# A change to a kernel

A Trainium2 kernel in raw Bass. Each change is traced through the code before it is run; then its result is given, and at the end why.

## The inputs

The reference program's inputs, by name, type and shape:

~~~text
x: float32 [16, 96, 96, 96]
L0_conv_w_mask: float32 [512, 96]
L0_conv_w_i1: float32 [288, 105]
L0_conv_b_i1: float32 [288]
L0_conv_w_i2: float32 [96, 288]
L0_conv_b_i2: float32 [96]
L0_conv_w_l1: float32 [144, 96]
L0_conv_b_l1: float32 [144]
L0_conv_w_l2: float32 [288, 144]
L0_conv_b_l2: float32 [288]
L0_conv_w_conv: float32 [96, 32]
L0_ffn_W1: float32 [384, 96]
L0_ffn_b1: float32 [384]
L0_ffn_W2: float32 [96, 384]
L0_ffn_b2: float32 [96]
~~~

## The kernel

This version passes the check below. Parts that the changes do not touch are left out, as marked.

~~~python
from contextlib import ExitStack
import concourse.bass as bass
from concourse import mybir
ALU = mybir.AluOpType
ACT = mybir.ActivationFunctionType
AX_X = mybir.AxisListType.X
F32 = mybir.dt.float32
F32R = mybir.dt.float32r
F16 = mybir.dt.float16
F8 = mybir.dt.float8e5
I32 = mybir.dt.int32
U32 = mybir.dt.uint32
P = 128
C = 96
J = 9
V = 512
NH = 3
H1 = 144
HA = 112
HB = H1 - HA
CC = 32
HID = 384
JC = J * C
JP = J * P
JM = JC + J + 1
HALF = [(0, 5), (5, 9)]
GROUPS = [(0, 2), (2, 4), (4, 6), (6, 8), (8, 9)]
# ... lines 28 to 36 stand in the diff
    SLOTS = NT + STORE
    assert (NT - LEAD) % UNROLL == 0
    x_rows = x_pm.rearrange("t p (j c) -> (t p j) c", c=C)
    with ExitStack() as ctx:
        def sb(name, shape, dt=F32):
            return ctx.enter_context(nc.sbuf_tensor(name, shape, dt))
        def sem(name):
            return ctx.enter_context(nc.semaphore(name))
        proto_rows = nc.dram_tensor("proto_rows", [V, 2 * C], F32, kind="Internal").ap()
        y_ps = [ctx.enter_context(nc.psum_tensor(f"y_ps{b}", [P, 2, 512], F32)) for b in range(2)]
        bank = [ctx.enter_context(nc.psum_tensor(f"bank{b}", [P, 512], F32)) for b in range(4)]
        bank16 = [b.bitcast(F16) for b in bank]
        ident = sb("ident", [P, P])
        ident16 = sb("ident16", [P, P], F16)
        iota_j = sb("iota_j", [P, J])
        row_base = sb("row_base", [P, 1])
# ... lines 53 to 62 left out
        i2_b = sb("i2_b", [C, 1])
# ... lines 64 to 87 left out
        wtmp = sb("wtmp", [P, 4])
        wtmp2 = sb("wtmp2", [P, 4])
# ... lines 90 to 113 stand in the diff
        junk_rstd = sb("junk_rstd", [P, J])
        x_index = [sb(f"x_index{b}", [P, 1], U32) for b in range(2)]
# ... lines 116 to 130 stand in the diff
        hid = sb("hid", [C, NH * P])
        vcs = sb("vcs", [C + 1, P])
# ... lines 133 to 139 stand in the diff
        h16 = sb("h16", [P, NH, J, P + 8], F16)
        h8 = [sb(f"h8{b}", [P, NH, JP], F8) for b in range(2)]
        z16 = sb("z16", [P, JC], F16)
        zb = sb("zb", [P, JC], F16)
        o_pm = [sb(f"o_pm{b}", [P, JC]) for b in range(2)]
# ... lines 145 to 148 left out
        s_comb = sem("comb_copied")
        s_apart = sem("waits_apart")
# ... lines 151 to 157 stand in the diff
        s_yd = sem("y_drained")
        s_dve = sem("dve_step")
        s_xi = sem("x_index_ready")
        s_xg = [sem(f"xsel_gathered{b}") for b in range(2)]
        s_xn = sem("xn_ready")
        s_xnf = sem("xnt_filled")
        s_xnt = sem("xnt_ready")
        s_ys = sem("ysel_filled")
        s_wi = sem("w_index_ready")
        s_wg = [sem(f"wsel_gathered{b}") for b in range(2)]
        s_pr = sem("prod_ready")
        s_prd = sem("prod_used")
        s_mi = sem("mix_in_ready")
        s_mf = sem("mix_t_filled")
        s_mt = sem("mix_t_ready")
        s_i1 = sem("i1_filled")
        s_hid = sem("hid_ready")
        s_i2 = sem("i2_filled")
        s_vcs = sem("vcs_ready")
        s_l1 = sem("l1_filled")
        s_h1h = sem("h1h_ready")
        s_h1l = sem("h1l_ready")
# ... lines 180 to 199 stand in the diff
        s_o = sem("out_ready")
        s_os = [sem(f"out_stored{b}") for b in range(2)]
        block = ctx.enter_context(nc.Block())
        class Run:
            def __init__(self, eng):
                self.eng, self.ahead = eng, None
            def live(self, s, stage):
                return self.ahead is not None or 0 <= s - stage < NT
            def wait(self, sem, value, per_slot=1):
                if self.ahead is not None:
                    assert value > 0
                    self.eng.wait_ge(sem, self.ahead * int(per_slot * UNROLL) + value)
                elif value > 0:
                    self.eng.wait_ge(sem, value)
            def landed(self, sems, t):
                n = len(sems)
                self.wait(sems[t % n], 16 * (t // n + 1), 16 / n)
            def apart(self):
                self.eng.sem_inc(s_apart, 1)
            def tile(self, t):
                return t if self.ahead is None else self.ahead * UNROLL + t
# ... lines 221 to 236 left out
            def done(self, ins):
                ins.then_inc(s_dve, 1)
                self.n += 1
                return self.n
            def need(self, n):
                self.run.wait(s_dve, n, self.per_slot)
# ... lines 243 to 249 left out
        STEPS = 23
        @block.sync
        def _(sp):
# ... lines 253 to 256 left out
            ]:
                sp.dma_start(dst, src).then_inc(s_setup, 16)
            sp.wait_ge(s_pool0, 2)
            sp.dma_start(l1_w[0:C, 0, 0:HA], w_l1t[:, 0:HA]).then_inc(s_setup, 16)
            sp.dma_start(l1_w[C:C + 1, 0, 0:HA], b_l1[:, 0:HA]).then_inc(s_setup, 16)
            for i in range(3):
                sp.dma_start(l1_w[0:C, 1, HB * i:HB * (i + 1)], w_l1t[:, HA:]).then_inc(s_setup, 16)
                sp.dma_start(l1_w[C:C + 1, 1, HB * i:HB * (i + 1)], b_l1[:, HA:]).then_inc(s_setup, 16)
            sp.wait_ge(s_dve0, 1)
# ... lines 266 to 277 stand in the diff
                    sp.dma_start(out[run.tile(t)], o_pm[t % 2][:]).then_inc(s_os[t % 2], 16)
            run.slots(slot)
            for b in range(2):
                sp.wait_ge(s_os[b], 16 * (NT // 2))
            sp.wait_ge(s_tab, 16)
        @block.gpsimd
        def _(pool):
            done = [0]
            def step(ins):
                ins.then_inc(s_pool0, 1)
# ... lines 288 to 298 left out
            for b in range(2):
                step(pool.memset(mix_in[b][:, C + J:], 1.0))
                step(pool.memset(tq[b][:], 0.0))
            step(pool.memset(va[:], 1.0))
            step(pool.memset(vcs[C:C + 1, :], 1.0))
            assert done[0] == POOL0
# ... lines 305 to 325 stand in the diff
                    t = s - STORE
                    run.wait(s_z, 2 * (t + 1), 2)
                    run.wait(s_o, t)
                    pool.tensor_tensor(zb[:], z16[:], f2_b[:].rearrange("p j c -> p (j c)"),
                                       ALU.add).then_inc(s_zb, 1)
# ... lines 331 to 358 stand in the diff
                    run.wait(s_mi, t - 1)
                    run.wait(s_pr, t - 1)
                    run.apart()
# ... lines 362 to 378 stand in the diff
            run = Run(act)
            for dst, src in [
                (l2_w[:, :, 0:HA], w_l2.rearrange("(c j) k -> c j k", j=J)[:, :, 0:HA]),
                *[(l2_w[:, :, HA + 1 + HB * i:HA + 1 + HB * (i + 1)],
# ... lines 383 to 394 left out
            def ffn1_out(s, k):
                if run.live(s, FFN):
                    t = s - FFN
                    q, r = k // 3, k % 3
                    run.wait(s_f1, NC * t + k + 1, NC)
                    run.wait(s_h16, NH * (t - 1) + q + 1, NH)
                    act.copy(y16[:, q, r, 0:TOK], bank[0][:, 0:TOK]).then_inc(s_y16, 1)
            def hidden8(s, stage, q):
                if run.live(s, stage):
                    t = s - stage
                    run.wait(s_h16, NH * t + q + 1, NH)
                    run.wait(s_f2, 2 * (t - 1), 2)
                    run.apart()
                    act.activation(h8[t % 2][:, q, :].rearrange("p (j l) -> p j l", l=P), h16[:, q, :, 0:P], ACT.Copy,
                                   saturate=False).then_inc(s_h8, 1)
            def ffn2_out(s, n):
                if run.live(s, FFN2):
                    t = s - FFN2
                    j0, j1 = HALF[n]
                    run.wait(s_f2, 2 * t + n + 1, 2)
# ... lines 415 to 462 stand in the diff
                    l1 = bank[2][0:HA + 1, 0:2 * P].rearrange("c (k p) -> c k p", k=2)
# ... lines 464 to 498 stand in the diff
            run = Run(pe)
            pe.wait_ge(s_dve0, 1)
            pe.wait_ge(s_pool0, POOL_A)
            for q in range(4):
                pe.transpose(bank[q][0:C, 0:P], proto[:, q, C:2 * C], ident[:]).then_inc(s_pe0, 1)
# ... lines 504 to 526 left out
            def claim(b, sem, value, per_slot=1):
                old, v, rate = reader[b]
                if rate or run.ahead is None:
                    run.wait(old, v, rate)
                reader[b] = [sem, value, per_slot]
# ... lines 532 to 534 left out
            def match(s, j):
                if run.live(s, MATCH):
# ... lines 537 to 539 left out
                    if j == 0:
                        run.wait(s_xl, t + 1)
                    if j == GROUPS[g][0]:
                        run.wait(s_yd, n - 1, NG)
# ... lines 544 to 546 left out
                    pe.matmul(y, hi, proto_lo[:], start=False, stop=False)
                    last = pe.matmul(y, lo, proto_hi[:], start=False, stop=True)
# ... lines 549 to 559 stand in the diff
                    last.then_inc(s_tf, 1)
            def ffn1(s, k):
                if run.live(s, FFN):
                    t = s - FFN
                    q, r = k // 3, k % 3
                    claim(0, s_y16, NC * t + k + 1, NC)
                    if k == 0:
                        run.wait(s_tt, 2 * (t + 1), 2)
                    pe.matmul(bank[0][:, 0:TOK], f1_w[:, q * P:(q + 1) * P],
                              tqt[t % 2][:, r * TOK:(r + 1) * TOK], start=True, stop=True).then_inc(s_f1, 1)
            def ffn2(s, n):
                if run.live(s, FFN2):
# ... lines 572 to 578 stand in the diff
                            last = pe.matmul(bank[2 - n][:, (j - j0) * C:(j - j0 + 1) * C],
                                             h8[t % 2][:, q, j * P:(j + 1) * P], f2_w[:, q, :],
# ... lines 581 to 590 stand in the diff
                    for m, (a, w) in enumerate([
                            (h1h[:, 0, :], comb_hi[:, 0, c0:c1]), (h1h[:, 0, :], comb_lo[:, c0:c1]),
                            (h1l[:], comb_hi[:, 0, c0:c1]),
# ... lines 594 to 659 stand in the diff
        def _(dve):
            run = Run(dve)
            def rsqrt_seed(va, ra, u):
                yield dve.tensor_scalar(u.bitcast(I32), va.bitcast(I32), 1, None, ALU.logical_shift_right)
                yield dve.tensor_scalar(ra.bitcast(I32), u.bitcast(I32), -1.0, float(0x5F3759DF),
                                        ALU.mult, ALU.add)
# ... lines 666 to 726 left out
            steps = Steps(run, STEPS)
            steps.n = once[0]
            steps.kept["base"] = once[0]
            def best_of_512(s, g):
                t = s - MATCH
                n = NG * t + g
                j0, j1 = GROUPS[g]
                run.wait(s_y, n + 1, NG)
                return dve.tensor_reduce(best_y[t % 2][:, j0:j1], y_ps[n % 2][:, 0:j1 - j0, :], AX_X,
# ... lines 736 to 894 stand in the diff
def kernel(x, L0_conv_w_mask, L0_conv_w_i1, L0_conv_b_i1, L0_conv_w_i2, L0_conv_b_i2, L0_conv_w_l1,
           L0_conv_b_l1, L0_conv_w_l2, L0_conv_b_l2, L0_conv_w_conv, L0_ffn_W1, L0_ffn_b1, L0_ffn_W2,
# ... lines 897 to 925 left out
~~~

## The check

Each version is built for the chip and then run in the instruction-level simulator with its race detector on. The run must end, and the outputs must be finite and agree with the reference within bounds. A version can fail by a data race, a semaphore race, a deadlock, NaN or inf, wrong values, a read of memory that it has not written, or a refusal by the build. The simulator fills memory that was never written with NaN and refuses most reads of bytes that still belong to an earlier tile.

## Change 1, to the kernel above

~~~diff
--- before.py
+++ after.py
@@ -28,9 +28,10 @@
 NG = len(GROUPS)
 NC = 9
 TOK = JP // 3
-SPLIT, MATCH, PICK, MIX, MIX2, NORM, NORM2, TURN, FFN, FFN2, STORE = range(11)
-UNROLL = 6
-LEAD = 14
+LOAD, SPLIT, MATCH, SELECT, PICK, MIX, INPUT, HIDDEN, CONV, NORM, FFN, FFN2, STORE = range(13)
+RING = 8
+UNROLL = 8
+LEAD = 16
 def build(nc, x_cm, x_pm, w_mask, w_i1t, b_i1, w_i2t, b_i2, w_l1t, b_l1, w_l2, b_l2, w_convt,
           w_1t, b_1, w_2t, b_2, out):
     NT = x_cm.shape[0]
@@ -90,24 +91,25 @@
         xc = [sb(f"xc{b}", [C, JP]) for b in range(2)]
         xh = [sb(f"xh{b}", [C, JP], F32R) for b in range(2)]
         xl = [sb(f"xl{b}", [C, JP], F32R) for b in range(2)]
-        xp = [sb(f"xp{b}", [P, JC]) for b in range(6)]
+        xp = [sb(f"xp{b}", [P, JC]) for b in range(RING)]
         best_y = [sb(f"best_y{b}", [P, J]) for b in range(2)]
         stats = [sb(f"stats{b}", [P, J, 6]) for b in range(2)]
         m_dif = sb("m_dif", [P, J])
         m_sq = sb("m_sq", [P, J])
         m_two = sb("m_two", [P, J])
-        mean2_x = [sb(f"mean2_x{b}", [P, J]) for b in range(6)]
-        mean_t = sb("mean_t", [P, J])
+        mean2_x = [sb(f"mean2_x{b}", [P, J]) for b in range(RING)]
+        neg_mean = [sb(f"neg_mean{b}", [P, J]) for b in range(2)]
         sq_t = sb("sq_t", [P, J])
         sq_junk = sb("sq_junk", [P, JC])
+        norm_b = sb("norm_b", [P, J])
         va = sb("va", [P, 3 * J])
-        ra = [sb(f"ra{b}", [P, 3 * J]) for b in range(3)]
+        ra = [sb(f"ra{b}", [P, 3 * J]) for b in range(RING)]
         r_t = sb("r_t", [P, 3 * J])
         r_u = sb("r_u", [P, 3 * J])
         r_v = sb("r_v", [P, 3 * J])
         r1 = sb("r1", [P, 3 * J])
         cosj = sb("cosj", [P, J])
-        top = [sb(f"top{b}", [P, 8]) for b in range(3)]
+        top = [sb(f"top{b}", [P, 8]) for b in range(4)]
         top_j = sb("top_j", [P, 8], U32)
         one_j = sb("one_j", [P, J])
         junk_mean = sb("junk_mean", [P, J])
@@ -116,15 +118,14 @@
         sel_mean = [sb(f"sel_mean{b}", [P, 1]) for b in range(2)]
         sel_rstd = [sb(f"sel_rstd{b}", [P, 1]) for b in range(2)]
         xsel = [sb(f"xsel{b}", [P, C]) for b in range(2)]
-        xn = [sb(f"xn{b}", [P, C]) for b in range(2)]
+        xn = [sb(f"xn{b}", [P, C]) for b in range(4)]
         xnt = sb("xnt", [C, P])
         top_v = sb("top_v", [P, 8])
         w_index = [sb(f"w_index{b}", [P, 8], U32) for b in range(2)]
         wsel = [sb(f"wsel{b}", [P, 2 * C]) for b in range(2)]
         prod = sb("prod", [P, JC])
-        t_dev = [sb(f"t_dev{b}", [P, JC]) for b in range(2)]
         simraw = sb("simraw", [P, J])
-        rest = sb("rest", [P, 1])
+        rest = [sb(f"rest{b}", [P, 1]) for b in range(2)]
         wterm = sb("wterm", [P, C])
         mix_in = [sb(f"mix_in{b}", [P, C + J + 1]) for b in range(2)]
         mix_t = sb("mix_t", [C + J + 1, P])
@@ -133,7 +134,7 @@
         h1f = sb("h1f", [HA + 1, 2, P])
         h1h = sb("h1h", [HA + 1, 2, P], F32R)
         h1l = sb("h1l", [HA + 1, P], F32R)
-        t_pm = [sb(f"t_pm{b}", [P, JC]) for b in range(6)]
+        t_pm = [sb(f"t_pm{b}", [P, JC]) for b in range(RING)]
         tq = [sb(f"tq{b}", [P, JC], F16) for b in range(2)]
         tqt = [sb(f"tqt{b}", [C, JP], F16) for b in range(2)]
         y16 = sb("y16", [P, NH, 3, TOK + 8], F16)
@@ -151,7 +152,7 @@
         s_pe0 = sem("pe_constants")
         s_tab = sem("proto_rows_stored")
         s_xc = [sem(f"xc_loaded{b}") for b in range(2)]
-        s_xp = [sem(f"xp_loaded{b}") for b in range(6)]
+        s_xp = [sem(f"xp_loaded{b}") for b in range(RING)]
         s_xh = sem("xh_ready")
         s_xl = sem("xl_ready")
         s_y = sem("y_filled")
@@ -180,20 +181,21 @@
         s_h1s = sem("h1h_low_part_ready")
         s_cv = sem("conv_filled")
         s_t = sem("t_ready")
-        s_mean = sem("mean_t_ready")
+        s_mean = sem("neg_mean_ready")
         s_sq = sem("sq_t_ready")
         s_va = sem("sq_t_used")
         s_rest = sem("rest_ready")
         s_wt = sem("wterm_ready")
         s_rt = sem("root_ready")
-        s_dev = sem("t_dev_ready")
         s_tq = sem("tq_ready")
+        s_nb = sem("norm_b_ready")
         s_tf = sem("tqt_filled")
         s_tt = sem("tqt_ready")
         s_f1 = sem("ffn1_filled")
         s_y16 = sem("y16_ready")
         s_h16 = sem("h16_ready")
         s_h8 = sem("h8_ready")
+        s_h8p = sem("h8_middle_ready")
         s_f2 = sem("ffn2_filled")
         s_z = sem("z16_ready")
         s_zb = sem("zb_ready")
@@ -266,12 +268,15 @@
             sp.dma_start(proto_rows.rearrange("(p q) c -> p q c", q=4), proto[:]).then_inc(s_tab, 16)
             run = Run(sp)
             def slot(s):
+                if run.live(s, LOAD):
+                    t = s
+                    run.wait(s_xh, t - 1)
+                    run.wait(s_xl, t - 1)
+                    sp.dma_start(xc[t % 2][:], x_cm[run.tile(t)]).then_inc(s_xc[t % 2], 16)
                 if run.live(s, SPLIT):
-                    run.wait(s_xh, s - 1)
-                    run.wait(s_xl, s - 1)
-                    sp.dma_start(xc[s % 2][:], x_cm[run.tile(s)]).then_inc(s_xc[s % 2], 16)
-                    run.wait(s_t, 2 * (s - 5), 2)
-                    sp.dma_start(xp[s % 6][:], x_pm[run.tile(s)]).then_inc(s_xp[s % 6], 16)
+                    t = s - SPLIT
+                    run.wait(s_t, 2 * (t - RING + 1), 2)
+                    sp.dma_start(xp[t % RING][:], x_pm[run.tile(t)]).then_inc(s_xp[t % RING], 16)
                 if run.live(s, STORE):
                     t = s - STORE
                     run.wait(s_o, t + 1)
@@ -305,21 +310,30 @@
             pool.wait_ge(s_tab, 16)
             run = Run(pool)
             def slot(s):
-                if run.live(s, PICK):
-                    t = s - PICK
+                if run.live(s, SELECT):
+                    t = s - SELECT
                     run.wait(s_xi, t + 1)
                     run.wait(s_xn, t - 1)
                     run.apart()
                     pool.indirect_dma_start(
                         out=xsel[t % 2][:], out_offset=None, in_=x_rows,
                         in_offset=bass.IndirectOffsetOnAxis(ap=x_index[t % 2][:, 0:1], axis=0)).then_inc(s_xg[t % 2], 16)
+                if run.live(s, MATCH) or run.live(s, NORM):
+                    run.wait(s_rt, s - MATCH + 1)
+                if run.live(s, FFN2):
+                    t = s - FFN2
+                    run.wait(s_h16, NH * t + 2, NH)
+                    run.wait(s_f2, 2 * (t - 1), 2)
+                    run.apart()
+                    pool.tensor_copy(h8[t % 2][:, 1, :].rearrange("p (j l) -> p j l", l=P), h16[:, 1, :, 0:P],
+                                     saturate=False).then_inc(s_h8p, 1)
                 if run.live(s, MIX):
                     t = s - MIX
                     run.landed(s_wg, t)
                     run.wait(s_prd, t)
                     pool.tensor_tensor(
                         prod[:].rearrange("p (j c) -> p j c", c=C),
-                        xp[t % 6][:].rearrange("p (j c) -> p j c", c=C),
+                        xp[t % RING][:].rearrange("p (j c) -> p j c", c=C),
                         wsel[t % 2][:, C:2 * C].unsqueeze(1).to_broadcast([P, J, C]),
                         ALU.mult).then_inc(s_pr, 1)
                 if run.live(s, STORE):
@@ -331,28 +345,19 @@
                     run.wait(s_zb, t + 1)
                     run.wait(s_t, 2 * (t + 1), 2)
                     run.landed(s_os, t - 2)
-                    pool.tensor_tensor(o_pm[t % 2][:], t_pm[t % 6][:], zb[:], ALU.add).then_inc(s_o, 1)
-                if run.live(s, NORM):
-                    t = s - NORM
-                    run.wait(s_mean, t + 1)
-                    run.wait(s_t, 2 * (t + 1), 2)
-                    run.wait(s_tq, t - 1)
-                    pool.tensor_tensor(
-                        t_dev[t % 2][:].rearrange("p (j c) -> p j c", c=C),
-                        t_pm[t % 6][:].rearrange("p (j c) -> p j c", c=C),
-                        mean_t[:].unsqueeze(2).to_broadcast([P, J, C]), ALU.subtract).then_inc(s_dev, 1)
-                if run.live(s, MIX2):
-                    t = s - MIX2
-                    run.wait(s_h1h, t + 1)
-                    run.wait(s_cv, 2 * t, 2)
-                    pool.tensor_tensor(h1l[:], h1f[:, 0, :], h1h[:, 0, :].bitcast(F32), ALU.subtract).then_inc(s_h1l, 1)
+                    pool.tensor_tensor(o_pm[t % 2][:], t_pm[t % RING][:], zb[:], ALU.add).then_inc(s_o, 1)
                 if run.live(s, SPLIT):
-                    t = s
+                    t = s - SPLIT
                     run.landed(s_xc, t)
                     run.wait(s_xh, t + 1)
                     run.wait(s_y, NG * (t - 1), NG)
                     pool.tensor_tensor(xl[t % 2][:], xc[t % 2][:], xh[t % 2][:].bitcast(F32),
                                        ALU.subtract).then_inc(s_xl, 1)
+                if run.live(s, HIDDEN):
+                    t = s - HIDDEN
+                    run.wait(s_h1h, t + 1)
+                    run.wait(s_cv, 2 * t, 2)
+                    pool.tensor_tensor(h1l[:], h1f[:, 0, :], h1h[:, 0, :].bitcast(F32), ALU.subtract).then_inc(s_h1l, 1)
                 if run.live(s, PICK):
                     t = s - PICK
                     run.wait(s_wi, t + 1)
@@ -362,17 +367,6 @@
                     pool.indirect_dma_start(
                         out=wsel[t % 2][:], out_offset=None, in_=proto_rows,
                         in_offset=bass.IndirectOffsetOnAxis(ap=w_index[t % 2][:, 0:1], axis=0)).then_inc(s_wg[t % 2], 16)
-                if run.live(s, NORM2):
-                    t = s - NORM2
-                    run.wait(s_rt, s)
-                    run.wait(s_dev, t + 1)
-                    run.wait(s_tf, 2 * (t - 1), 2)
-                    run.apart()
-                    pool.tensor_tensor(
-                        tq[t % 2][:].bitcast(F8).rearrange("p (j c b) -> p j c b", j=J, b=2)[:, :, :, 1],
-                        t_dev[t % 2][:].rearrange("p (j c) -> p j c", c=C),
-                        ra[(s - MATCH) % 3][:, 2 * J:3 * J].unsqueeze(2).to_broadcast([P, J, C]), ALU.mult,
-                        saturate=False).then_inc(s_tq, 1)
             run.slots(slot)
         @block.scalar
         def _(act):
@@ -415,48 +409,68 @@
                     run.wait(s_zb, t)
                     act.copy(z16[:, j0 * C:j1 * C], bank[2 - n][:, 0:(j1 - j0) * C]).then_inc(s_z, 1)
             def turned(s, n):
-                if run.live(s, TURN):
-                    t = s - TURN
+                if run.live(s, NORM):
+                    t = s - NORM
                     j0, j1 = HALF[n]
                     run.wait(s_tf, 2 * t + n + 1, 2)
                     run.wait(s_f1, NC * (t - 1), NC)
                     act.copy(tqt[t % 2][:, j0 * P:j1 * P], bank16[3 - n][0:C, 0:(j1 - j0) * P]).then_inc(s_tt, 1)
             def squares(s, js):
+                if run.live(s, CONV):
+                    t = s - CONV
+                    for j in js:
+                        if j == 0:
+                            run.wait(s_t, 2 * (t + 1), 2)
+                            run.wait(s_mean, t + 1)
+                            run.wait(s_va, t)
+                            run.apart()
+                        ins = act.activation(sq_junk[:, j * C:(j + 1) * C], t_pm[t % RING][:, j * C:(j + 1) * C],
+                                             ACT.Square, bias=neg_mean[t % 2][:, j:j + 1], accum_out=sq_t[:, j:j + 1])
+                    if js[-1] == J - 1:
+                        ins.then_inc(s_sq, 1)
+            def normed(s, js):
                 if run.live(s, NORM):
                     t = s - NORM
+                    q = tq[t % 2][:].bitcast(F8).rearrange("p (j c b) -> p j c b", j=J, b=2)
                     for j in js:
                         if j == 0:
-                            run.wait(s_dev, t + 1)
-                            run.wait(s_va, t)
-                        ins = act.activation(sq_junk[:, j * C:(j + 1) * C], t_dev[t % 2][:, j * C:(j + 1) * C],
-                                             ACT.Square, accum_out=sq_t[:, j:j + 1])
-                    if js[-1] == J - 1:
-                        ins.then_inc(s_sq, 1)
+                            run.wait(s_nb, t + 1)
+                            run.wait(s_tf, 2 * (t - 1), 2)
+                            run.apart()
+                        ins = act.activation(q[:, j, :, 1], t_pm[t % RING][:, j * C:(j + 1) * C], ACT.Identity,
+                                             bias=norm_b[:, j:j + 1],
+                                             scale=ra[(s - MATCH) % RING][:, 2 * J + j:2 * J + j + 1], saturate=False)
+                    ins.then_inc(s_tq, 1)
             def slot(s):
                 ffn1_out(s, 0)
-                hidden8(s, FFN2, 1)
+                if run.live(s, HIDDEN):
+                    t = s - HIDDEN
+                    run.wait(s_i2, t + 1)
+                    run.wait(s_l1, t)
+                    act.activation(vcs[0:C, :], bank[1][0:C, 0:P], ACT.Tanh, bias=i2_b[:, 0:1]).then_inc(s_vcs, 1)
                 ffn1_out(s, 1)
+                if run.live(s, PICK):
+                    t = s - PICK
+                    run.wait(s_xnf, t + 1)
+                    run.wait(s_ys, t)
+                    act.copy(xnt[:], bank[1][0:C, 0:P]).then_inc(s_xnt, 1)
+                normed(s, range(0, 5))
+                hidden8(s, FFN2, 2)
+                ffn1_out(s, 2)
+                normed(s, range(5, 9))
+                if run.live(s, INPUT):
+                    t = s - INPUT
+                    run.wait(s_mf, t + 1)
+                    run.wait(s_i2, t)
+                    act.copy(mix_t[:], bank[1][0:C + J + 1, 0:P]).then_inc(s_mt, 1)
                 if run.live(s, SPLIT):
-                    t = s
+                    t = s - SPLIT
                     run.landed(s_xc, t)
                     run.wait(s_y, NG * (t - 1), NG)
                     act.copy(xh[t % 2][:], xc[t % 2][:]).then_inc(s_xh, 1)
-                if run.live(s, MIX2):
-                    t = s - MIX2
-                    run.wait(s_i2, t + 1)
-                    run.wait(s_l1, t)
-                    act.activation(vcs[0:C, :], bank[1][0:C, 0:P], ACT.Tanh, bias=i2_b[:, 0:1]).then_inc(s_vcs, 1)
-                ffn1_out(s, 2)
-                hidden8(s, FFN2, 2)
                 ffn1_out(s, 3)
-                if run.live(s, MIX):
-                    t = s - MIX
-                    run.landed(s_wg, t)
-                    run.wait(s_rest, t + 1)
-                    run.wait(s_mi, t)
-                    act.activation(wterm[:], wsel[t % 2][:, 0:C], ACT.Copy, scale=rest[:, 0:1]).then_inc(s_wt, 1)
-                if run.live(s, MIX2):
-                    t = s - MIX2
+                if run.live(s, HIDDEN):
+                    t = s - HIDDEN
                     run.wait(s_l1, t + 1)
                     run.wait(s_h1l, t)
                     run.wait(s_h1s, t)
@@ -464,35 +478,30 @@
                     act.activation(h1f[:], l1, ACT.Relu)
                     run.wait(s_cv, 2 * t, 2)
                     act.activation(h1h[:], l1, ACT.Relu).then_inc(s_h1h, 1)
-                if run.live(s, PICK):
-                    t = s - PICK
-                    run.wait(s_xnf, t + 1)
-                    run.wait(s_ys, t)
-                    act.copy(xnt[:], bank[1][0:C, 0:P]).then_inc(s_xnt, 1)
-                turned(s, 0)
-                ffn1_out(s, 4)
                 if run.live(s, MIX):
                     t = s - MIX
-                    run.wait(s_mf, t + 1)
-                    run.wait(s_i2, t)
-                    act.copy(mix_t[:], bank[1][0:C + J + 1, 0:P]).then_inc(s_mt, 1)
-                turned(s, 1)
-                ffn1_out(s, 5)
-                hidden8(s, FFN, 0)
-                squares(s, range(0, 2))
-                if run.live(s, MIX):
-                    t = s - MIX
+                    run.landed(s_wg, t)
+                    run.wait(s_rest, t + 1)
+                    run.wait(s_mi, t)
+                    act.activation(wterm[:], wsel[t % 2][:, 0:C], ACT.Copy, scale=rest[t % 2][:, 0:1]).then_inc(s_wt, 1)
+                ffn1_out(s, 4)
+                turned(s, 0)
+                if run.live(s, INPUT):
+                    t = s - INPUT
                     run.wait(s_i1, t + 1)
                     run.wait(s_i2, t)
                     act.activation(hid[:], bank[1][0:C, 0:NH * P], ACT.Relu).then_inc(s_hid, 1)
+                turned(s, 1)
+                ffn1_out(s, 5)
+                squares(s, range(0, 3))
+                ffn2_out(s, 0)
                 ffn1_out(s, 6)
-                squares(s, range(2, 5))
-                ffn2_out(s, 0)
+                hidden8(s, FFN, 0)
+                squares(s, range(3, 5))
+                ffn2_out(s, 1)
                 ffn1_out(s, 7)
-                squares(s, range(5, 7))
-                ffn2_out(s, 1)
+                squares(s, range(5, 9))
                 ffn1_out(s, 8)
-                squares(s, range(7, 9))
             run.slots(slot)
         @block.tensor
         def _(pe):
@@ -549,11 +558,11 @@
                     if j == GROUPS[g][1] - 1:
                         last.then_inc(s_y, 1)
             def turn(s, n):
-                if run.live(s, TURN):
-                    t = s - TURN
+                if run.live(s, NORM):
+                    t = s - NORM
                     j0, j1 = HALF[n]
                     claim(3 - n, s_tt, 2 * t + n + 1, 2)
-                    run.wait(s_tq, t + 1)
+                    run.wait(s_tq, 2 * t + n + 1, 2)
                     for j in range(j0, j1):
                         last = pe.transpose(bank16[3 - n][0:C, (j - j0) * P:(j - j0 + 1) * P],
                                             tq[t % 2][:, j * C:(j + 1) * C], ident16[:])
@@ -572,7 +581,8 @@
                     t = s - FFN2
                     j0, j1 = HALF[n]
                     claim(2 - n, s_z, 2 * t + n + 1, 2)
-                    run.wait(s_h8, NH * (t + 1), NH)
+                    run.wait(s_h8, 2 * (t + 1), 2)
+                    run.wait(s_h8p, t + 1)
                     run.apart()
                     for j in range(j0, j1):
                         for q in range(NH):
@@ -581,10 +591,10 @@
                                              start=(q == 0), stop=(q == NH - 1))
                     last.then_inc(s_f2, 1)
             def conv(s, n):
-                if run.live(s, NORM):
-                    t = s - NORM
+                if run.live(s, CONV):
+                    t = s - CONV
                     j0, j1 = HALF[n]
-                    claim(2 + n, s_t, 2 * t + n + 1, 2)
+                    claim(2 + n, *((s_t, 2 * t + 1, 2) if n == 0 else (s_mean, t + 1, 1)))
                     run.wait(s_h1l, t + 1)
                     run.wait(s_h1s, t + 1)
                     c0, c1 = (0, j1 * C) if n == 0 else (j0 * C, JM)
@@ -594,66 +604,82 @@
                             (h1h[0:3 * HB, 1, :], comb_hi[0:3 * HB, 1, c0:c1])]):
                         last = pe.matmul(bank[2 + n][:, 0:c1 - c0], a, w, start=(m == 0), stop=(m == 3))
                     last.then_inc(s_cv, 1)
-            def slot(s):
-                pick, mix, mix2 = (run.live(s, z) for z in (PICK, MIX, MIX2))
-                K, X, B = s - PICK, s - MIX, s - MIX2
-                match(s, 0)
-                conv(s, 0)
-                ffn1(s, 0)
-                match(s, 1)
-                conv(s, 1)
-                ffn1(s, 1)
-                match(s, 2)
-                if mix2:
-                    claim(1, s_vcs, B + 1)
-                    run.wait(s_hid, B + 1)
+            def hidden2(s):
+                if run.live(s, HIDDEN):
+                    t = s - HIDDEN
+                    claim(1, s_vcs, t + 1)
+                    run.wait(s_hid, t + 1)
                     pe.matmul(bank[1][0:C, 0:P], lin_w[:], mix_t[:], start=True, stop=False)
                     for q in range(NH):
                         last = pe.matmul(bank[1][0:C, 0:P], relu_w[:, q, :], hid[:, q * P:(q + 1) * P],
                                          start=False, stop=(q == NH - 1))
                     last.then_inc(s_i2, 1)
-                ffn1(s, 2)
-                match(s, 3)
-                ffn1(s, 3)
-                match(s, 4)
-                if mix2:
-                    claim(2, s_h1h, B + 1)
-                    run.wait(s_vcs, B + 1)
+            def layer1(s):
+                if run.live(s, HIDDEN):
+                    t = s - HIDDEN
+                    claim(2, s_h1h, t + 1)
+                    run.wait(s_vcs, t + 1)
                     for k in range(2):
                         last = pe.matmul(bank[2][0:HA + 1, k * P:(k + 1) * P], l1_w[:, k, :], vcs[:],
                                          start=True, stop=True)
                     last.then_inc(s_l1, 1)
-                if pick:
-                    claim(1, s_xnt, K + 1)
-                    run.wait(s_xn, K + 1)
-                    pe.transpose(bank[1][0:C, 0:P], xn[K % 2][:], ident[:]).then_inc(s_xnf, 1)
-                turn(s, 0)
-                ffn1(s, 4)
-                match(s, 5)
-                if mix:
-                    claim(1, s_mt, X + 1)
-                    run.wait(s_mi, X + 1)
-                    pe.transpose(bank[1][0:C + J + 1, 0:P], mix_in[X % 2][:], ident[:]).then_inc(s_mf, 1)
-                turn(s, 1)
-                ffn1(s, 5)
-                match(s, 6)
-                if pick:
-                    claim(3, s_wi, K + 1)
-                    run.wait(s_xnt, K + 1)
+            def turn_x(s):
+                if run.live(s, PICK):
+                    t = s - PICK
+                    claim(1, s_xnt, t + 1)
+                    run.wait(s_xn, t + 1)
+                    pe.transpose(bank[1][0:C, 0:P], xn[t % 4][:], ident[:]).then_inc(s_xnf, 1)
+            def pick(s):
+                if run.live(s, PICK):
+                    t = s - PICK
+                    claim(3, s_wi, t + 1)
+                    run.wait(s_xnt, t + 1)
                     pe.matmul(bank[3][:], xnt[:], proto_t[:], start=True, stop=True).then_inc(s_ys, 1)
-                if mix:
-                    claim(1, s_hid, X + 1)
-                    run.wait(s_mt, X + 1)
+            def turn_mix(s):
+                if run.live(s, INPUT):
+                    t = s - INPUT
+                    claim(1, s_mt, t + 1)
+                    run.wait(s_mi, t + 1)
+                    pe.transpose(bank[1][0:C + J + 1, 0:P], mix_in[t % 2][:], ident[:]).then_inc(s_mf, 1)
+            def hidden1(s):
+                if run.live(s, INPUT):
+                    t = s - INPUT
+                    claim(1, s_hid, t + 1)
+                    run.wait(s_mt, t + 1)
                     for q in range(NH):
                         last = pe.matmul(bank[1][0:C, q * P:(q + 1) * P], i1_w[:, q * C:(q + 1) * C], mix_t[:],
                                          start=True, stop=True)
                     last.then_inc(s_i1, 1)
+            def slot(s):
+                match(s, 0)
+                ffn1(s, 0)
+                hidden2(s)
+                match(s, 1)
+                ffn1(s, 1)
+                turn_x(s)
+                conv(s, 0)
+                match(s, 2)
+                ffn1(s, 2)
+                turn_mix(s)
+                conv(s, 1)
+                layer1(s)
+                match(s, 3)
+                ffn1(s, 3)
+                turn(s, 0)
+                match(s, 4)
+                ffn1(s, 4)
+                hidden1(s)
+                pick(s)
+                turn(s, 1)
+                match(s, 5)
+                ffn1(s, 5)
+                match(s, 6)
+                ffn2(s, 0)
                 ffn1(s, 6)
                 match(s, 7)
-                ffn2(s, 0)
+                ffn2(s, 1)
                 ffn1(s, 7)
                 match(s, 8)
-                ffn2(s, 1)
                 ffn1(s, 8)
             run.slots(slot, skip)
         @block.vector
@@ -736,159 +762,165 @@
                                          ALU.max).then_inc(s_yd, 1)
             def x_stats(s, js):
                 if run.live(s, SPLIT):
+                    t = s - SPLIT
                     for j in js:
                         if j == 0:
-                            run.landed(s_xp, s)
-                        ins = dve.bn_stats(stats[(s + 1) % 2][:, j, :], xp[s % 6][:, j * C:(j + 1) * C])
+                            run.landed(s_xp, t)
+                        ins = dve.bn_stats(stats[t % 2][:, j, :], xp[t % RING][:, j * C:(j + 1) * C])
                     if js[-1] == J - 1:
                         steps.kept["x"] = steps.done(ins)
             def ffn_bias(s, stage, q):
                 if run.live(s, stage):
                     t = s - stage
                     run.wait(s_y16, NC * t + 3 * (q + 1), NC)
+                    if q == 1:
+                        run.wait(s_h8p, t)
                     dve.tensor_scalar(h16[:, q, :, 0:P], y16[:, q, :, 0:TOK], f1_b[:, q:q + 1], 0.0, ALU.add,
                                       ALU.max).then_inc(s_h16, 1)
+            def residual(s, n):
+                if run.live(s, CONV):
+                    t = s - CONV
+                    j0, j1 = HALF[n]
+                    run.wait(s_cv, 2 * t + n + 1, 2)
+                    dve.tensor_tensor(t_pm[t % RING][:, j0 * C:j1 * C], bank[2 + n][:, 0:(j1 - j0) * C],
+                                      xp[t % RING][:, j0 * C:j1 * C], ALU.add).then_inc(s_t, 1)
             def slot(s):
-                M, K, X, N, N2 = s - MATCH, s - PICK, s - MIX, s - NORM, s - NORM2
-                match, pick, mix, norm, norm2 = (run.live(s, z) for z in (MATCH, PICK, MIX, NORM, NORM2))
-                some = match or norm2
-                r, st = ra[M % 3], stats[s % 2]
+                M, S, K, X, I, N, N2 = (s - z for z in (MATCH, SELECT, PICK, MIX, INPUT, CONV, NORM))
+                match, select, pick, mix, inp, conv, norm = (
+                    run.live(s, z) for z in (MATCH, SELECT, PICK, MIX, INPUT, CONV, NORM))
+                some = match or norm
+                r, st = ra[M % RING], stats[M % 2]
                 begin = steps.n
-                def residual(n):
-                    if norm:
-                        j0, j1 = HALF[n]
-                        run.wait(s_cv, 2 * N + n + 1, 2)
-                        dve.tensor_tensor(t_pm[N % 6][:, j0 * C:j1 * C], bank[2 + n][:, 0:(j1 - j0) * C],
-                                          xp[N % 6][:, j0 * C:j1 * C], ALU.add).then_inc(s_t, 1)
-                def root(k):
-                    if not some:
-                        return d_va
-                    steps.need(d_va)
-                    if k == 6:
-                        dve.scalar_tensor_tensor(r[:], r_u[:], 5.0, r1[:], ALU.add, ALU.mult).then_inc(s_rt, 1)
-                        return d_va
-                    return steps.done([
-                        lambda: dve.tensor_tensor(r_t[:], r[:], r[:], ALU.mult),
-                        lambda: dve.scalar_tensor_tensor(r_u[:], r_t[:], -0.5 * 0.375, va[:], ALU.mult, ALU.mult),
-                        lambda: dve.scalar_tensor_tensor(r1[:], r_u[:], 1.5 * 0.375, r[:], ALU.add, ALU.mult),
-                        lambda: dve.tensor_tensor(r_t[:], r1[:], r1[:], ALU.mult),
-                        lambda: dve.scalar_tensor_tensor(r_v[:], r_t[:], 1 / 0.375 ** 2, va[:], ALU.mult, ALU.mult),
-                        lambda: dve.scalar_tensor_tensor(r_u[:], r_v[:], -10.0 / 3, r_v[:], ALU.add, ALU.mult),
-                    ][k]())
-                d_x, d_va = steps.kept.get("x"), None
-                if norm2:
-                    run.wait(s_sq, N2 + 1)
-                    dve.tensor_scalar(va[:, 2 * J:], sq_t[:], 1.0 / C, 1e-5, ALU.mult, ALU.add).then_inc(s_va, 1)
-                residual(0)
+                if select:
+                    rs = ra[S % RING]
+                    run.wait(s_rt, S + 1)
+                    run.wait(s_yd, NG * (S + 1), NG)
+                    d = steps.done(dve.tensor_tensor(cosj[:], best_y[S % 2][:], rs[:, 0:J], ALU.mult))
+                if conv:
+                    run.wait(s_h1h, N + 1)
+                    dve.tensor_tensor(h1h[0:HB, 1, :], h1f[0:HB, 1, :], h1h[0:HB, 1, :].bitcast(F32),
+                                      ALU.subtract).then_inc(s_h1s, 1)
+                if select:
+                    steps.need(d)
+                    run.apart()
+                    d = steps.done(dve.max(top[S % 4][:], cosj[:]))
                 if match:
-                    if s == MATCH:
-                        steps.need(d_x)
-                    steps.done(dve.tensor_tensor(mean2_x[M % 6][:], st[:, :, 1], st[:, :, 4], ALU.add))
-                    steps.done(dve.tensor_tensor(m_dif[:], st[:, :, 1], st[:, :, 4], ALU.subtract))
+                    steps.need(steps.kept["x"])
+                    d_dif = steps.done(dve.tensor_tensor(m_dif[:], st[:, :, 1], st[:, :, 4], ALU.subtract))
                     d_two = steps.done(dve.tensor_tensor(m_two[:], st[:, :, 2], st[:, :, 5], ALU.add))
-                ffn_bias(s, FFN2, 2)
+                if select:
+                    steps.need(d)
+                    run.apart()
+                    d = steps.done(dve.max_index(top_j[:], top[S % 4][:], cosj[:]))
                 if match:
-                    steps.need(d_two)
+                    steps.need(d_dif)
                     d_sq = steps.done(dve.scalar_tensor_tensor(m_sq[:], m_dif[:], C / 4.0, m_dif[:], ALU.mult, ALU.mult))
-                if norm:
-                    run.wait(s_cv, 2 * N + 2, 2)
-                    dve.scalar_tensor_tensor(mean_t[:], mean2_x[N % 6][:], 0.5,
-                                             bank[3][:, JC - HALF[1][0] * C:JC - HALF[1][0] * C + J],
-                                             ALU.mult, ALU.add).then_inc(s_mean, 1)
-                residual(1)
+                if inp:
+                    steps.need(steps.kept["sim"])
+                    dve.tensor_tensor(mix_in[I % 2][:, C:C + J], simraw[:], ra[I % RING][:, 0:J],
+                                      ALU.mult).then_inc(s_prd, 1)
+                if select:
+                    steps.need(d)
+                    dve.tensor_tensor(x_index[S % 2][:], top_j[:, 0:1], row_base[:], ALU.add).then_inc(s_xi, 1)
                 if match:
                     steps.need(d_sq)
                     d_m2 = steps.done(dve.tensor_tensor(va[:, 0:J], m_two[:], m_sq[:], ALU.add))
-                    best_of_512(s, 0)
+                if inp:
+                    run.wait(s_wt, I + 1)
+                    dve.scalar_tensor_tensor(mix_in[I % 2][:, 0:C], xn[I % 4][:], top[I % 4][:, 0:1], wterm[:],
+                                             ALU.mult, ALU.add).then_inc(s_mi, 1)
+                if norm:
+                    run.wait(s_sq, N2 + 1)
+                    dve.tensor_scalar(va[:, 2 * J:], sq_t[:], 1.0 / C, 1e-5, ALU.mult, ALU.add).then_inc(s_va, 1)
+                if match:
                     steps.need(d_m2)
                     d_va = steps.done(dve.tensor_scalar(va[:, J:2 * J], va[:, 0:J], 1.0 / C, 1e-6, ALU.mult, ALU.add))
-                elif norm2:
-                    d_va = steps.n
                 if pick:
                     run.landed(s_xg, K)
-                    if not match:
-                        steps.need(steps.kept["sel"])
-                    dve.tensor_scalar(xn[K % 2][:], xsel[K % 2][:], sel_mean[K % 2][:, 0:1], sel_rstd[K % 2][:, 0:1],
+                    steps.need(steps.kept["sel"])
+                    dve.tensor_scalar(xn[K % 4][:], xsel[K % 2][:], sel_mean[K % 2][:, 0:1], sel_rstd[K % 2][:, 0:1],
                                       ALU.subtract, ALU.mult).then_inc(s_xn, 1)
+                if select:
+                    d_one = steps.done(dve.tensor_scalar(one_j[:], iota_j[:], top_j[:, 0:1], None, ALU.is_equal))
+                seed = rsqrt_seed(va[:], r[:], r_t[:])
                 if some:
-                    seed = rsqrt_seed(va[:], r[:], r_t[:])
-                    steps.need(d_va)
-                    if not match:
+                    if match:
+                        steps.need(d_va)
+                    if norm:
                         run.wait(s_va, N2 + 1)
                     d_va = steps.done(next(seed))
-                if mix:
-                    dve.tensor_scalar(rest[:], top[X % 3][:, 0:1], -1.0, 1.0, ALU.mult, ALU.add).then_inc(s_rest, 1)
-                    run.wait(s_pr, X + 1)
-                    d_sim = steps.done(dve.tensor_reduce(simraw[:], prod[:].rearrange("p (j c) -> p j c", c=C),
-                                                         AX_X, ALU.add))
+                if select:
+                    steps.need(d_one)
+                    dve.tensor_tensor_reduce(junk_mean[:], one_j[:], mean2_x[S % RING][:], 0.5, 0.0, ALU.mult, ALU.add,
+                                             sel_mean[S % 2][:])
                 if some:
                     steps.need(d_va)
                     d_va = steps.done(next(seed))
-                d_va = root(0)
+                if select:
+                    steps.kept["sel"] = steps.done(dve.tensor_tensor_reduce(
+                        junk_rstd[:], one_j[:], rs[:, J:2 * J], 1.0, 0.0, ALU.mult, ALU.add, sel_rstd[S % 2][:]))
+                if some:
+                    steps.need(d_va)
+                    d_va = steps.done(dve.tensor_tensor(r_t[:], r[:], r[:], ALU.mult))
+                if select:
+                    steps.done(dve.tensor_scalar(row_base[:], row_base[:], float(JP), None, ALU.add))
+                if some:
+                    steps.need(d_va)
+                    d_va = steps.done(dve.scalar_tensor_tensor(r_u[:], r_t[:], -0.5 * 0.375, va[:], ALU.mult, ALU.mult))
                 if mix:
-                    dve.tensor_tensor(mix_in[X % 2][:, C:C + J], simraw[:], ra[X % 3][:, 0:J],
-                                      ALU.mult).then_inc(s_prd, 1)
-                    run.wait(s_wt, X + 1)
-                    dve.scalar_tensor_tensor(mix_in[X % 2][:, 0:C], xn[X % 2][:], top[X % 3][:, 0:1], wterm[:],
-                                             ALU.mult, ALU.add).then_inc(s_mi, 1)
-                d_va = root(1)
+                    dve.tensor_scalar(rest[X % 2][:], top[X % 4][:, 0:1], -1.0, 1.0, ALU.mult, ALU.add).then_inc(s_rest, 1)
+                if some:
+                    steps.need(d_va)
+                    d_va = steps.done(dve.scalar_tensor_tensor(r1[:], r_u[:], 1.5 * 0.375, r[:], ALU.add, ALU.mult))
+                if match:
+                    steps.done(dve.tensor_tensor(mean2_x[M % RING][:], st[:, :, 1], st[:, :, 4], ALU.add))
+                if some:
+                    steps.need(d_va)
+                    d_va = steps.done(dve.tensor_tensor(r_t[:], r1[:], r1[:], ALU.mult))
+                    steps.need(d_va)
+                    d_va = steps.done(dve.scalar_tensor_tensor(r_v[:], r_t[:], 1 / 0.375 ** 2, va[:], ALU.mult, ALU.mult))
+                    steps.need(d_va)
+                    d_va = steps.done(dve.scalar_tensor_tensor(r_u[:], r_v[:], -10.0 / 3, r_v[:], ALU.add, ALU.mult))
+                    steps.need(d_va)
+                    dve.scalar_tensor_tensor(r[:], r_u[:], 5.0, r1[:], ALU.add, ALU.mult).then_inc(s_rt, 1)
+                if norm:
+                    run.wait(s_rt, s - MATCH + 1)
+                    run.wait(s_tq, 2 * N2, 2)
+                    dve.tensor_tensor(norm_b[:], neg_mean[N2 % 2][:], r[:, 2 * J:], ALU.mult).then_inc(s_nb, 1)
+                ffn_bias(s, FFN2, 2)
+                if match:
+                    best_of_512(s, 0)
+                residual(s, 0)
                 if match:
                     best_of_512(s, 1)
-                d_va = root(2)
-                ffn_bias(s, FFN, 0)
-                d_va = root(3)
-                x_stats(s, [0])
-                d_va = root(4)
+                residual(s, 1)
+                if conv:
+                    dve.scalar_tensor_tensor(neg_mean[N % 2][:], mean2_x[N % RING][:], -0.5,
+                                             bank[3][:, JC - HALF[1][0] * C:JC - HALF[1][0] * C + J],
+                                             ALU.mult, ALU.subtract).then_inc(s_mean, 1)
+                x_stats(s, [0, 1, 2])
                 if match:
                     best_of_512(s, 2)
-                d_va = root(5)
-                x_stats(s, [1])
-                d_va = root(6)
-                x_stats(s, [2, 3])
-                if run.live(s, MIX2):
-                    run.wait(s_h1h, s - MIX2 + 1)
-                    dve.tensor_tensor(h1h[0:HB, 1, :], h1f[0:HB, 1, :], h1h[0:HB, 1, :].bitcast(F32),
-                                      ALU.subtract).then_inc(s_h1s, 1)
+                ffn_bias(s, FFN, 0)
                 if pick:
                     run.wait(s_ys, K + 1)
                     run.apart()
                     d_top = steps.done(dve.max(top_v[:], bank[3][:]))
-                if match:
-                    best_of_512(s, 3)
+                x_stats(s, [3])
                 if pick:
                     steps.need(d_top)
                     run.apart()
                     dve.max_index(w_index[K % 2][:], top_v[:], bank[3][:]).then_inc(s_wi, 1)
-                x_stats(s, [4])
+                if match:
+                    best_of_512(s, 3)
+                x_stats(s, [4, 5, 6, 7, 8])
+                ffn_bias(s, FFN, 1)
+                if mix:
+                    run.wait(s_pr, X + 1)
+                    steps.kept["sim"] = steps.done(dve.tensor_reduce(
+                        simraw[:], prod[:].rearrange("p (j c) -> p j c", c=C), AX_X, ALU.add))
                 if match:
                     best_of_512(s, 4)
-                x_stats(s, [5])
-                if match:
-                    if not pick:
-                        run.wait(s_rt, s)
-                    run.wait(s_yd, NG * (M + 1), NG)
-                    d = steps.done(dve.tensor_tensor(cosj[:], best_y[M % 2][:], r[:, 0:J], ALU.mult))
-                ffn_bias(s, FFN, 1)
-                if match:
-                    steps.need(d)
-                    run.apart()
-                    d = steps.done(dve.max(top[M % 3][:], cosj[:]))
-                x_stats(s, [6, 7])
-                if match:
-                    steps.need(d)
-                    run.apart()
-                    d = steps.done(dve.max_index(top_j[:], top[M % 3][:], cosj[:]))
-                x_stats(s, [8])
-                if match:
-                    steps.need(d)
-                    dve.tensor_tensor(x_index[M % 2][:], top_j[:, 0:1], row_base[:], ALU.add).then_inc(s_xi, 1)
-                    d = steps.done(dve.tensor_scalar(one_j[:], iota_j[:], top_j[:, 0:1], None, ALU.is_equal))
-                    steps.kept["base"] = steps.done(dve.tensor_scalar(row_base[:], row_base[:], float(JP), None, ALU.add))
-                    steps.need(d)
-                    dve.tensor_tensor_reduce(junk_mean[:], one_j[:], mean2_x[M % 6][:], 0.5, 0.0, ALU.mult, ALU.add,
-                                             sel_mean[M % 2][:])
-                    steps.kept["sel"] = steps.done(dve.tensor_tensor_reduce(
-                        junk_rstd[:], one_j[:], r[:, J:2 * J], 1.0, 0.0, ALU.mult, ALU.add, sel_rstd[M % 2][:]))
                 if run.ahead is not None:
                     assert steps.n - begin == STEPS, steps.n - begin
             run.slots(slot, steps.skip)
~~~

### Trace

1. The diff, in order.
- Constants: 13 stages (LOAD=0, SPLIT=1, MATCH=2, SELECT=3, PICK=4, MIX=5, INPUT=6, HIDDEN=7, CONV=8, NORM=9, FFN=10, FFN2=11, STORE=12), RING=8, UNROLL=8, LEAD=16.
- Buffers: `xp`, `mean2_x`, `ra`, `t_pm` become rings of 8; `top`, `xn` of 4; `rest` of 2; `neg_mean` and `norm_b` are new; `mean_t` and `t_dev` go.
- Semaphores: `s_nb`, `s_h8p` new, `s_dev` gone, `s_tq` now 2 per tile, `s_h8` 2 per tile.
- SP: the `xc` load moves to LOAD; the `xp` load stays in SPLIT, now a slot later.
- Pool: waits on `s_rt`, takes the middle `h8` copy, loses both normalising operations.
- Scalar: `squares` with a bias, `normed`, new order.
- PE: helpers, new order, new claims.
- Vector: the slot is rewritten.

2. Does the loop stay consistent with the rings? UNROLL is 8, so indices modulo 8, 4 and 2 repeat per trip. `landed(s_xp, t)` advances 16/8*8 = 16 per trip, matching one more load of each ring entry. At s=16 the smallest stage index is 4 (STORE), so `landed(s_os, t - 2)` gives 32 and `s_t, 2 * (t - RING + 1)` at t=15 gives 16; every value is positive, as `assert value > 0` asks. At s=NT-1 LOAD takes tile NT-1, still live.

3. Does `STEPS = 23` still hold? The `done` calls in a full slot: cosj, max, m_dif, m_two, max_index, m_sq, va 0:J, va J:2J, one_j (9); two seeds, sel, r_t, row_base, r_u, r1, mean2_x (17); r_t, r_v, r_u (20); top_v, x_stats, sim (23). It agrees.

4. Vector read-after-write. The Trainium skill's VectorE page says that the drain alone does not make a same-engine read after a write safe, so each needs a wait. `m_sq` needs `d_dif`; the va sum needs `d_sq`, which also covers the earlier `m_two`; the seed needs `d_va` and `s_va, N2 + 1`. `x_index` reads `row_base`, stepped last slot before the counted max_index. `mix_in` reads `simraw` after `kept["sim"]`, `xn` reads the selections after `kept["sel"]`. `norm_b` waits `s_rt, s - MATCH + 1`, incremented by the instruction just before it, and `neg_mean` was written a slot earlier. At s=2 the count of `s_rt` becomes 1 = 2-2+1, and SELECT at s=3 waits S+1 = 1. All closed.

5. Ring lifetimes. `ra[t%8]` is written in slot t+2, read by SELECT at t+3 and INPUT at t+6, and its last columns by `normed` in the slot of writing; rewriting comes 8 slots later, after `run.wait(s_tq, 2 * N2, 2)` has covered that `normed`. `mean2_x[t%8]`: written t+2, last read t+8, rewritten t+10. `top[t%4]`: t+3 to t+6, rewritten t+7. `xn[t%4]`: t+4 to t+6, rewritten t+8. `t_pm[t%8]`: written t+8, `o_pm` reads at t+12, rewritten t+16; Vector has by then waited on `s_pr` from Pool's slot t+13. For the last rewrite, slot NT+7 for tile NT-1, the old reader ran in slot NT+3 and `s_pr` is still waited for in slot NT+4. Closed.

6. `xp[t%8]` reload: `2 * (t - 7)` means residuals through tile t-8 are complete. Pool's `prod` of that tile was waited for by Vector three slots before. Closed.

7. `h16` and `h8`: does Pool's new copy race? Middle part of tile t is written in slot t+10, copied in t+11 after `s_h16, NH * t + 2`. The rewrite for t+1 in slot t+11 waits `if q == 1: run.wait(s_h8p, t)` with its own t, exactly the copies through the previous tile. Parts 0 and 2 are guarded through Scalar order: the awaited `s_y16` follows the previous `hidden8`. Part 2 of tile t lands in slot t+11 before part 0 of t+1, so `s_h8` = 2(t+1) when `ffn2` may start. `h8[t%2]` reuse waits `s_f2, 2 * (t - 1)`.

8. Normalising. `neg_mean` = -0.5*mean2 - psum is minus the former mean; Square with that bias gives (t-mean)^2; Identity with scale r and bias -mean*r gives (t-mean)*r. ScalarE takes both operands per partition. `normed` splits at 5 as HALF does, and `turn` waits `2 * t + n + 1`. `tq[t%2]` waits `s_tf, 2 * (t - 1)`. `neg_mean[t%2]` is rewritten two slots on; Vector waited `s_sq` of tile t in between. `sq_t` waits `s_va, t`. Does `squares` see finished data? It waits both `s_t` and `s_mean`. Low bytes of `tq` remain the memset zeros.

9. PSUM. Bank 1 on PE: hidden2, turn_x, turn_mix, hidden1, ffn2(1); Scalar drains vcs, xnt, mix_t, hid, z in that order. Bank 2: conv0, layer1, turn1, ffn2(0), each claim waiting on the previous reader. Bank 3: conv1, turn0, pick; conv1's reader is now `s_mean`, whose instruction follows residual(1) on Vector's in-order queue, so both reads precede turn0. The PSUM page warns that two engines on one bank and quadrant collide; the claims prevent it.

10. Deadlock, a middle slot s. Vector up to `norm_b` needs only results of slot s-1: `s_h1h`, `s_wt`, `s_sq`, the gather, `s_tq`. So Pool's `s_rt` wait ends. PE reaches layer1, which needs residual(0); residual(0) needs conv0 and match 0,1, all earlier on PE. best_of(1) needs match 3, after layer1. turn0 needs `s_mean`, after best_of(1); match 3 precedes turn0. best_of(2) needs match 5, behind pick, which needs turned0; Scalar before turned0 needs ffn1(4), wterm and layer1, none held by best_of(2). ffn2(0) needs `s_h8p`, from Pool after `s_rt`. best_of(3) needs match 7 behind ffn1(6), which needs only `s_y16` of k=5. `prod` needs `s_prd` of this slot, early on Vector; `sim` follows. Does Scalar's ffn2_out wait on Pool's zb of tile t-1? Yes, and zb's own waits are `s_z` and `s_o`, both of slot s-1; before it in Pool's queue stand this slot's `s_rt` and `s_prd` waits. No cycle.

11. First and last slots. Slots 2 to 8 compute roots with `va` columns 2J on at the memset 1.0, finite. In slots NT+2 to NT+8 only `norm` drives the root; `some` and Pool's condition match.
`mix_in[t%2]` rewriting at t+8: is the earlier transpose finished? Slot t+6's best_of or, late, residual waits for PE work after turn_mix. Closed.

12. `w_index` and `x_index` reuse two slots on: Vector has waited, through `s_pr` and `s_xg`, for the gathers that read them. `wsel` reuse waits `s_mi, t - 1` and `s_pr, t - 1`, covering tile t-2. Growth of SBUF is about 8.5 KiB per partition net of `t_dev`. `pool.tensor_copy` has both operands in SBUF; its `saturate` argument is the one spelling the printed code does not show on that call.

13. Nothing found fails. The riskiest new access is Pool's read of `h16` part 1 against Vector's rewrite, closed by `run.wait(s_h8p, t)`. Unprinted lines of the loop driver and the builder's handling of the copy leave a small doubt. The forecast is that the version passes.

Verdict before the run: it passes the check (chance of passing: 82 in 100).

### Result

The version passed the check.

## Why change 1 passed

A near version failed with a data race:

~~~text
RaceCondition: Single-core race (core 0)
WRITE(xn0) without proper synchronization with prior op READ(xn0) which is DVE instruction #236, but this WRITE is only synchronized with DVE instructions through #235.
Prior Instruction I-8073 : DVE TensorScalarPtr wait:S[wterm_ready]>=1 out=[dt.float32@mix_in0_set:[[106, 128], [1, 96]]] in=[dt.float32@xn0_set:[[96, 128], [1, 96]], dt.float32@top0_set:[[8, 128], [1, 1]], dt.float32@wterm_set:[[96, 128], [1, 96]]] op0=AluOpType.mult reverse0=False op1=AluOpType.add reverse1=False apply_transpose=False is_tensor_scalar_addr=False is_scalar_tensor_tensor=True is_tensor_tensor_scan=False negate_second_output=False  update:S[mix_in_ready]++1
[cut]
~~~

From that version to this one:

~~~diff
--- before.py
+++ after.py
@@ -119,5 +119,5 @@
         sel_rstd = [sb(f"sel_rstd{b}", [P, 1]) for b in range(2)]
         xsel = [sb(f"xsel{b}", [P, C]) for b in range(2)]
-        xn = [sb(f"xn{b}", [P, C]) for b in range(2)]
+        xn = [sb(f"xn{b}", [P, C]) for b in range(4)]
         xnt = sb("xnt", [C, P])
         top_v = sb("top_v", [P, 8])
@@ -629,5 +629,5 @@
                     claim(1, s_xnt, t + 1)
                     run.wait(s_xn, t + 1)
-                    pe.transpose(bank[1][0:C, 0:P], xn[t % 2][:], ident[:]).then_inc(s_xnf, 1)
+                    pe.transpose(bank[1][0:C, 0:P], xn[t % 4][:], ident[:]).then_inc(s_xnf, 1)
             def pick(s):
                 if run.live(s, PICK):
@@ -774,4 +774,6 @@
                     t = s - stage
                     run.wait(s_y16, NC * t + 3 * (q + 1), NC)
+                    if q == 1:
+                        run.wait(s_h8p, t)
                     dve.tensor_scalar(h16[:, q, :, 0:P], y16[:, q, :, 0:TOK], f1_b[:, q:q + 1], 0.0, ALU.add,
                                       ALU.max).then_inc(s_h16, 1)
@@ -826,5 +828,5 @@
                 if inp:
                     run.wait(s_wt, I + 1)
-                    dve.scalar_tensor_tensor(mix_in[I % 2][:, 0:C], xn[I % 2][:], top[I % 4][:, 0:1], wterm[:],
+                    dve.scalar_tensor_tensor(mix_in[I % 2][:, 0:C], xn[I % 4][:], top[I % 4][:, 0:1], wterm[:],
                                              ALU.mult, ALU.add).then_inc(s_mi, 1)
                 if norm:
@@ -837,5 +839,5 @@
                     run.landed(s_xg, K)
                     steps.need(steps.kept["sel"])
-                    dve.tensor_scalar(xn[K % 2][:], xsel[K % 2][:], sel_mean[K % 2][:, 0:1], sel_rstd[K % 2][:, 0:1],
+                    dve.tensor_scalar(xn[K % 4][:], xsel[K % 2][:], sel_mean[K % 2][:, 0:1], sel_rstd[K % 2][:, 0:1],
                                       ALU.subtract, ALU.mult).then_inc(s_xn, 1)
                 if select:
~~~

The risky place is the life of `xn`. Tile t is written in slot t+4 (PICK) and last read in slot t+6 (INPUT), by the Vector instruction that fills `mix_in[I % 2][:, 0:C]`.

With `xn[K % 2]`, tile t+2 is written in slot t+6, shortly after that read. The message shows this for tile 0 in slot 6: the reader waits `S[wterm_ready]>=1`, and the write of `xn0` is ordered only through #235, while the reader is #236. The reader signals only `s_mi`. The waits before the write are `need(d_m2)`, `landed(s_xg, K)` and `need(kept["sel"])`; #235 is likely the `va` sum behind `d_m2`, counted just before the reader.

With four buffers the next writer of the slot is tile t+4, in slot t+8. Slot t+7 contains `run.wait(s_wt, I + 1)` for tile t+1; Scalar raises that count only after `run.wait(s_mi, t)`, which for tile t+1 means tile t's read is complete. The PE transpose is covered by `run.wait(s_ys, K + 1)`.

The rule is the checker's, from the message: program order on Vector does not order a write after a read. The Trainium skill's VectorE page calls same-engine read-after-write unsafe.

The trace in hindsight. The forecast was right. Step 5 carries the deciding fact, "`xn[t%4]`: t+4 to t+6, rewritten t+8", but closes it by slot distance without naming a wait; the near run shows that program order alone is refused. One link that closes it is `s_mi` to `s_wt`; an earlier one is `steps.need(d_va)` before the seed in slot t+6, which waits for a step counted after the read.

Step 12 is loose in one figure, "about 8.5 KiB": the printed shapes sum to 8400 bytes, 8.2 KiB, before any padding.

Step 13 named the `h16` read as riskiest; its line `run.wait(s_h8p, t)` does hold, but the message shown names `xn0`. What happens without that wait alone: not run.

The pass settles the doubt over the unprinted loop driver and over `saturate` on `pool.tensor_copy`, both left open on unseen ground.

To carry over. When a ring shrinks or stages move so that a Vector write reuses a buffer Vector read earlier, find a semaphore that the reader, or a later Vector compute instruction (not a `sem_inc`), raises and a wait through which Vector learns of it before the write, or an explicit drain of Vector between the two; the order of lines and a distance in slots are not enough for this checker.
